# A change to a kernel

A Trainium2 kernel in raw Bass. Each change is traced through the code before it is run; then its result is given, and at the end why.

## The inputs

From the reference program:

~~~python
kernel_name = 'mk_seq_postln_d1_jaxref_r8_22b9d2'
_drawn_inputs = setup_inputs
def setup_inputs(seed: int=0):
    np.random.seed(seed)
    _w = jnp.asarray
    def _L0_attn_setup():
        import jax, jax.numpy as jnp
        import numpy as np
        B, S, E, H = (8, 128, 128, 16)
        EPS = 0.001
        key = jax.random.key(seed)
        ks = jax.random.split(key, 5)
        x = jax.random.normal(ks[0], (B, S, E), dtype=jnp.float32)
        Wq = jax.random.normal(ks[1], (E, E), dtype=jnp.float32) * 0.02
        Wk = jax.random.normal(ks[2], (E, E), dtype=jnp.float32) * 0.02
        Wv = jax.random.normal(ks[3], (E, E), dtype=jnp.float32) * 0.02
        rel_table = jax.random.normal(ks[4], (2 * S - 1, H), dtype=jnp.float32) * 0.02
        gamma = jnp.ones((E,), dtype=jnp.float32)
        beta = jnp.zeros((E,), dtype=jnp.float32)
        return {'x': x, 'Wq': Wq, 'Wk': Wk, 'Wv': Wv, 'rel_table': rel_table, 'gamma': gamma, 'beta': beta}
    _L0_attn_in = _L0_attn_setup()
    def _L0_ffn_setup():
        import jax, jax.numpy as jnp
        import numpy as np
        TOP_K = 4
        key = jax.random.key(seed)
        ks = jax.random.split(key, 5)
        B, T, D = (2, 128, 128)
        P, PD = (32, 32)
        return {'x': jax.random.normal(ks[0], (B, T, D), dtype=jnp.float32), 'hasher_w': jax.random.normal(ks[1], (PD, D), dtype=jnp.float32) * 0.03, 'keys': jax.random.normal(ks[2], (P, PD), dtype=jnp.float32) * 0.1, 'values_down': jax.random.normal(ks[3], (P, D, PD), dtype=jnp.float32) * 0.01, 'values_up': jax.random.normal(ks[4], (P, PD, D), dtype=jnp.float32) * 0.01, 'scale': jnp.full((1,), 0.1, dtype=jnp.float32)}
    _L0_ffn_in = _L0_ffn_setup()
    _d = {'L0_attn_x': _L0_attn_in['x'], 'L0_attn_Wq': _L0_attn_in['Wq'], 'L0_attn_Wk': _L0_attn_in['Wk'], 'L0_attn_Wv': _L0_attn_in['Wv'], 'L0_attn_rel_table': _L0_attn_in['rel_table'], 'L0_attn_gamma': _L0_attn_in['gamma'], 'L0_attn_beta': _L0_attn_in['beta'], 'L0_ffn_hasher_w': _L0_ffn_in['hasher_w'], 'L0_ffn_keys': _L0_ffn_in['keys'], 'L0_ffn_values_down': _L0_ffn_in['values_down'], 'L0_ffn_values_up': _L0_ffn_in['values_up'], 'L0_ffn_scale': _L0_ffn_in['scale']}
    _x0 = _d['L0_attn_x']
    _d['L0_attn_x'] = jax.random.normal(jax.random.fold_in(jax.random.key(seed), 1), (4, 512, 128), dtype=_x0.dtype)
    del _x0
    return _d
def setup_inputs(seed=0):
    import zlib
    import numpy as np
    out = dict(_drawn_inputs(seed))
    spreads = {'L0_attn_gamma': (1.0, 0.2), 'L0_attn_beta': (0.0, 0.1)}
    factors = {'L0_attn_Wq': 8.0,
     'L0_attn_Wk': 8.0,
     'L0_ffn_hasher_w': 42.005,
     'L0_ffn_keys': 41.407,
     'L0_ffn_values_down': 44.173,
     'L0_ffn_values_up': 40.714}
    for name, (base, spread) in spreads.items():
        noise = np.random.default_rng([zlib.crc32(name.encode()), seed]).standard_normal(out[name].shape)
        drawn = base * np.exp(spread * noise) if base else spread * noise
        out[name] = jnp.asarray(drawn.astype(out[name].dtype))
    for name, factor in factors.items():
        out[name] = (out[name] * factor).astype(out[name].dtype)
    return out
~~~

## The kernel

This version passes the check below. Parts that the changes do not touch are left out, as marked.

~~~python
import concourse.bass as bass
from concourse import mybir
from contextlib import ExitStack
def bass_postln_attention_product_key_ffn(nc, x, w_q, w_k, w_v, rel_table, gamma, beta,
                                          hasher_w, keys, values_down, values_up, ffn_scale, out):
    F32, BF16 = mybir.dt.float32, mybir.dt.bfloat16
    ALU, ACT, AX = mybir.AluOpType, mybir.ActivationFunctionType, mybir.AxisListType
    B, S, E = x.shape
    H = rel_table.shape[1]
    D = E // H
    P = 128
    C = S // P
    J = 4
    G = H // J
    U = G * C
    NE, PD = keys.shape
    NJ = P // PD
    FJ = NE // NJ
    PAIRS, HALF_TILE = G // 2, 16
    TOPK = 4
    PARTS = 3
    TERMS = PARTS * PARTS * D
    SHIFT_ROW = TERMS
    SCORE_SCALE = float(E) ** -0.5
    LEAD = 7
    EARLY = (LEAD - 1) * C
    HPB = S // H
    LAST = rel_table.shape[0] - 1
    NWIN = S
# ... lines 30 to 33 left out
    CG = sum(constant_from((g + 1) * J - 1) == 0 for g in range(G))
# ... lines 35 to 38 left out
    with ctx:
# ... lines 40 to 43 left out
        def sem(name):
            return ctx.enter_context(nc.semaphore(name))
        ident, ident_bf = sb("ident", [P, P]), sb("ident_bf", [P, P], BF16)
        minus_half, zeros = sb("minus_half", [P, C]), sb("zeros", [P, NE])
        wq_sb, wk_sb, wv_sb = sb("wq_sb", [P, E]), sb("wk_sb", [P, E]), sb("wv_sb", [P, E])
        gamma_sb, beta_sb = sb("gamma_sb", [P, E]), sb("beta_sb", [P, E])
        hasher_sb, keys_sb, keys_t = sb("hasher_sb", [PD, E]), sb("keys_sb", [NE, PD]), sb("keys_t", [PD, NE])
        sim_w = sb("sim_w", [P, NE])
# ... lines 52 to 55 left out
        rel_t = sb("rel_t", [P, NWIN])
        x_sb = sb("x_sb", [P, B, C, E])
        x_t = sb("x_t", [P, 2, S])
        parts = sb("parts", [P, B, 2, PARTS, S], BF16)
        resid = sb("resid", [P, 2, 2, S])
        v_all = sb("v_all", [P, C, H, B, D])
        v_cur = sb("v_cur", [P, C, H, TILE])
        q_stack, k_stack = sb("q_stack", [P, H, S], BF16), sb("k_stack", [P, H, S], BF16)
        neg_max = sb("neg_max", [P, 2, J * C])
        shift_parts = sb("shift_parts", [P, P // (J * C), J * C], BF16)
# ... lines 66 to 71 left out
        bias_t = sb("bias_t", [P, 2, S])
# ... lines 73 to 79 left out
        sim, top = sb("sim", [P, C, NE]), sb("top", [P, C, 8])
        sdiff, sexp = sb("sdiff", [P, C, NE]), sb("sexp", [P, C, NE])
        above, ties, rank = sb("above", [P, C, NE]), sb("ties", [P, C, NE]), sb("rank", [P, C, NE])
        keep, mask, wexp = sb("keep", [P, C, NE]), sb("mask", [P, C, NE]), sb("wexp", [P, C, NE])
        n_above, wsum, winv, wscale = sb("n_above", [P, C]), sb("wsum", [P, C]), sb("winv", [P, C]), sb("wscale", [P, C])
        w_tok, w_res = sb("w_tok", [P, C, NE]), sb("w_res", [P, C, NE])
        w_parts, w_t = sb("w_parts", [P, C, PARTS, NE], BF16), sb("w_t", [PARTS * NE, S], BF16)
        spread = sb("spread", [PARTS * NE, FJ, NJ, PD], BF16)
# ... lines 88 to 90 left out
        y, y_out = sb("y", [P, C, E]), sb("y_out", [P, C, E])
        st_ps = pb("st_ps", [P, 3, S])
        sm_ps = pb("sm_ps", [P, 2, S])
        ov_ps = pb("ov_ps", [P, S])
        mi_ps = pb("mi_ps", [P, S])
        si_ps = pb("si_ps", [P, S])
        stack_dram = nc.dram_tensor("stack_dram", [B, 2, H, D * PARTS * PARTS, S], BF16, kind="Internal").ap()
        rel_dram = nc.dram_tensor("rel_dram", [NWIN + P // H, H], F32, kind="Internal").ap()
        waits_met = sem("waits_met")
        consts_made, stack_set = sem("consts_made"), sem("stack_set")
        x_loaded = [sem(f"x_loaded{b}") for b in range(B)]
# ... lines 102 to 108 stand in the diff
        parts_written = [sem(f"parts_written{b}") for b in range(B)]
        stack_loaded = [sem(f"stack_loaded{g}") for g in range(G)]
        shift_loaded = [sem(f"shift_loaded{g}") for g in range(G)]
        table_mm, table_copied = sem("table_mm"), sem("table_copied")
        bias_mm, bias_copied, bias_turned, bias_kept = (
            sem("bias_mm"), sem("bias_copied"), sem("bias_turned"), sem("bias_kept"))
        scores_ready, probs_ready, pv_done = sem("scores_ready"), sem("probs_ready"), sem("pv_done")
        sm_ready, max_ready = sem("sm_ready"), sem("max_ready")
        shift_chain, shift_split = sem("shift_chain"), sem("shift_split")
        v_ready, o_copied, rsum_ready = sem("v_ready"), sem("o_copied"), sem("rsum_ready")
        xb_ready = sem("xb_ready")
        misc_ready, misc_done, hidden_made = sem("misc_ready"), sem("misc_done"), sem("hidden_made")
        side_ready, side_done = sem("side_ready"), sem("side_done")
        dve_step, pool_step, act_step = sem("dve_step"), sem("pool_step"), sem("act_step")
        spread_made, w_split, w_chain = sem("spread_made"), sem("w_split"), sem("w_chain")
        tail_spread, tail_copied = sem("tail_spread"), sem("tail_copied")
        tail_made, late_step, late_pool = sem("tail_made"), sem("late_step"), sem("late_pool")
        weighed, tail_weighed = sem("weighed"), sem("tail_weighed")
        y_made, y_stored = sem("y_made"), sem("y_stored")
        def maxima_of(t, u, more):
            if t == 0 and u < C:
                return [divmod(k, C) for k in range(EARLY + u * (C + 1), EARLY + (u + 1) * (C + 1))]
            return [(u + LEAD, c) for c in range(C) if more or u + LEAD < U]
# ... lines 132 to 171 left out
        def down_bank(t, j):
            return st_ps[:, j % 3, :] if t == B else mi_ps[:, :]
        def tail_bank(j):
            return [ov_ps[:, :], sm_ps[:, 0, :], sm_ps[:, 1, :], mi_ps[:, :]][j % 4]
        def score_bank(k):
            return 1 if k == U * J - 1 else k % 3
        def scores_since(k):
            return next(n for n in range(1, 5) if score_bank((k - n) % (U * J)) == score_bank(k))
# ... lines 180 to 182 left out
        POOL_STEPS = ["bias", "aeps", "acentre", "apow", "ascale", "gamma", "resid", "beps", "bcentre", "bpow",
# ... lines 184 to 190 left out
        def pool_at(f, name):
            tail = f == B - 1
            if name in LATE_POOL:
                return f * len(LATE_POOL) + ((LATE_POOL_TAIL if tail else LATE_POOL).index(name) + 1)
# ... lines 195 to 204 stand in the diff
            return t == 0
        def apart(engine):
            engine.sem_inc(waits_met, 1)
        def rounds(engine, round_):
            for t, kind in enumerate(KINDS):
# ... lines 210 to 212 left out
        def _(sp):
            def load_slice(t, g):
                if not is0(t):
                    sp.wait_ge(scores_ready, (t - 1) * (J * U) + J * C * (g + 1))
                    apart(sp)
                for a, stack in enumerate((q_stack, k_stack)):
                    src = stack_dram[t, a, g * J:(g + 1) * J]
                    sp.dma_start(stack[0:TERMS, g * J:(g + 1) * J, :], src.rearrange("h r s -> r h s")) \
                      .then_inc(stack_loaded[g], 16)
            def load_shift(t, g):
                sp.wait_ge(misc_done, shift_job(t, g, is_kept))
                sp.dma_start(q_stack[SHIFT_ROW:SHIFT_ROW + PARTS, g * J:(g + 1) * J, :]
                             .rearrange("i h (c q) -> i (h c) q", c=C), shift_rows[:, :]).then_inc(shift_loaded[g], 16)
            sp.sem_inc(y_stored, 1)
            for b in range(B):
                sp.dma_start(x_sb[:, b], x[b].rearrange("(c p) e -> p c e", p=P)).then_inc(x_loaded[b], 16)
                if b == 0:
                    for dst, src in ((wq_sb, w_q), (wk_sb, w_k), (wv_sb, w_v)):
                        sp.dma_start(dst[:], src).then_inc(proj_loaded, 16)
            sp.dma_start(beta_sb[:], bass.AP(beta.tensor, 0, [[0, P], [1, E]])).then_inc(beta_loaded, 16)
            sp.dma_start(rel_dram[0:LAST + 1, :], rel_table).then_inc(rel_written, 16)
            sp.dma_start(rel_dram[LAST + 1:, :],
                         bass.AP(rel_table.tensor, LAST * H, [[0, NWIN + P // H - LAST - 1], [1, H]])).then_inc(rel_written, 16)
            sp.wait_ge(rel_written, 32)
            sp.dma_start(rel_win[:], bass.AP(rel_dram.tensor, 0, [[H, P], [H * P, NWIN // P], [1, P]])) \
              .then_inc(rel_loaded, 16)
            sp.dma_start(hasher_sb[:], hasher_w).then_inc(keys_loaded, 16)
            sp.dma_start(keys_sb[:], keys).then_inc(keys_loaded, 16)
            def write_parts(b, heads, written):
                for a in range(2):
                    sp.wait_ge(*((first_split, a + 1) if b == 0 else (low_made, split_count(b, a))))
                    rows = stack_dram[b, a, heads].rearrange("h (d i j) s -> (h d) i j s", i=PARTS, j=PARTS)
                    for n in range(PARTS):
                        dst = rows[:, :, n, :] if a == 0 else rows[:, n, :, :]
                        sp.dma_start(dst, parts[heads.start * D:heads.stop * D, b, a]).then_inc(written, 16)
# ... lines 248 to 254 stand in the diff
                load_slice(0, g)
            load_shift(0, 0)
            sp.dma_start(gamma_sb[:], bass.AP(gamma.tensor, 0, [[0, P], [1, E]])).then_inc(rows_loaded, 16)
            sp.dma_start(scale_sb[:], bass.AP(ffn_scale.tensor, 0, [[0, P], [1, 1]])).then_inc(rows_loaded, 16)
            write_parts(1, slice(0, H), parts_written[1])
            sp.dma_start(down_sb[:], values_down.rearrange("n d p -> d n p")).then_inc(experts_loaded, 16)
            sp.dma_start(up_sb[:], values_up.rearrange("(j n) p d -> (n p) j d", j=FJ)).then_inc(experts_loaded, 16)
            def round_(t, attention, experts, more, late):
                if attention:
                    if not is0(t):
                        load_slice(t, G - 1)
                    load_shift(t, 1)
                    for b in [1] if t == 0 else range(2, B) if t == 1 else []:
                        sp.wait_ge(parts_written[b], 2 * PARTS * 16)
                    if more:
                        load_slice(t + 1, 0)
                    load_shift(t, 2)
                    if is0(t):
# ... lines 273 to 285 left out
            def store(f):
                sp.wait_ge(y_made, f + 1)
                apart(sp)
                sp.dma_start(out[f].rearrange("(c p) e -> p c e", p=P), y_out[:]).then_inc(y_stored, 16)
            rounds(sp, round_)
            store(B - 1)
            sp.wait_ge(y_stored, 16 * B + 1)
        @block.gpsimd
        def _(pool):
            def split_shift(t, g):
                n, m = t * G + g, neg_max[:, g % 2, :]
                pool.wait_ge(max_ready, n * (J * C) + J * C)
                if not (is0(t) and g == 0):
                    pool.wait_ge(misc_ready, shift_job(t, g - 1, is_misc) if g else shift_job(t - 1, G - 1, is_misc))
                    apart(pool)
                nc.gpsimd.tensor_copy(shift_parts[:, 0, :], m).then_inc(shift_chain, 1)
                pool.wait_ge(shift_chain, n * 3 + 1)
                nc.gpsimd.tensor_sub(shift_res[:], m, shift_parts[:, 0, :]).then_inc(shift_chain, 1)
                pool.wait_ge(shift_chain, n * 3 + 2)
                apart(pool)
                nc.gpsimd.tensor_copy(shift_parts[:, 1, :], shift_res[:]).then_inc(shift_chain, 1)
                pool.wait_ge(shift_chain, n * 3 + 3)
                nc.gpsimd.tensor_sub(shift_parts[:, 2, :], shift_res[:], shift_parts[:, 1, :]).then_inc(shift_split, 1)
            def fetch_values(t, g):
                if not is0(t):
                    pool.wait_ge(pv_done, (t - 1) * U + C * (g + 1))
                    apart(pool)
                first = HALF_TILE * (g % 2)
                nc.gpsimd.tensor_copy(v_cur[:, :, g * J:(g + 1) * J, first:first + D],
                                      v_all[:, :, g * J:(g + 1) * J, t, :]).then_inc(v_ready, 1)
            def norm(f, k, eps, dst, src, centre=True):
                made, done = (late_step, late_pool) if k == "c" else (dve_step, pool_step)
                m, v, scale = (late_mv, late_veps, late_rstd) if k == "c" else (mv, veps, rstd)
                pool.wait_ge(made, dve_at(f, k + "mv"))
                apart(pool)
                nc.gpsimd.tensor_scalar(v[:], m[:, :, 1], eps, None, ALU.add).then_inc(done, 1)
# ... lines 322 to 348 left out
            def low_parts(b):
                for a in range(2):
                    pool.wait_ge(mid_made, split_count(b, a))
                    nc.gpsimd.tensor_sub(parts[:, b, a, 2, :], resid[:, b % 2, a], parts[:, b, a, 1, :]) \
                        .then_inc(low_made, 1)
            nc.gpsimd.memset(ident[:], 0.0).then_inc(consts_made, 1)
            pool.wait_ge(consts_made, 1)
            nc.gpsimd.affine_select(out=ident[:], in_=ident[:], compare_op=ALU.not_equal, fill=1.0, base=0,
                                    pattern=[[-1, P]], channel_multiplier=1).then_inc(consts_made, 1)
            two_ones = 1.0019378662109375
            pool.wait_ge(consts_made, 2)
            nc.gpsimd.memset(k_stack[64:96].bitcast(F32), two_ones).then_inc(stack_set, 1)
            pool.wait_ge(stack_set, 1)
            nc.gpsimd.memset(v_cur[:], 0.0).then_inc(consts_made, 1)
            nc.gpsimd.memset(minus_half[:], -0.5).then_inc(consts_made, 1)
            nc.gpsimd.memset(zeros[:], 0.0).then_inc(consts_made, 1)
            nc.gpsimd.memset(shift_parts[:], 0.0).then_inc(consts_made, 1)
            pool.wait_ge(consts_made, 6)
            nc.gpsimd.tensor_copy(ident_bf[:], ident[:]).then_inc(consts_made, 1)
            for half in range(2):
                sums = v_cur[:].rearrange("p c (n k j) w -> p c n k j w", n=PAIRS, k=2)[:, :, :, half]
                last = HALF_TILE * half + D
# ... lines 371 to 390 stand in the diff
                if i:
                    pool.wait_ge(spread_made, i)
                nc.gpsimd.tensor_copy(spread[rows], ident[rows, rows].rearrange("r (j n) -> r j n", j=FJ).unsqueeze(3)
                                      .to_broadcast([NE, FJ, NJ, PD])).then_inc(spread_made, 1)
            pool.wait_ge(spread_made, PARTS)
            def round_(t, attention, experts, more, late):
                f = t - 1
                if attention and not is0(t):
                    fetch_values(t, G - 1)
                if experts and attention:
                    pool.wait_ge(misc_done, job(t, f"o{PAIRS - 1}", is_kept))
                    nc.gpsimd.tensor_tensor(z[:].rearrange("p c (h d) -> p c h d", d=D),
                                            attn[:].rearrange("p c (h d) -> p c h d", d=D),
# ... lines 404 to 409 stand in the diff
                    late_norm(t - 2)
                elif experts:
                    norm(f, "a", EPS_ATTENTION, z[:], z[:]).then_inc(pool_step, 1)
                    pool.wait_ge(pool_step, pool_at(f, "ascale"))
                    nc.gpsimd.tensor_tensor(z[:], z[:], gamma_sb[:].unsqueeze(1).to_broadcast([P, C, E]),
                                            ALU.mult).then_inc(pool_step, 1)
                    pool.wait_ge(pool_step, pool_at(f, "gamma"))
                    nc.gpsimd.tensor_tensor(z[:], z[:], x_sb[:, f], ALU.add).then_inc(pool_step, 1)
                    if late:
                        pool.wait_ge(side_done, job(t, f"up{FJ - 1}", is_side))
# ... lines 420 to 425 stand in the diff
                        fetch_values(t + 1, 0)
                if experts:
                    pool.wait_ge(dve_step, dve_at(f, "top"))
                    nc.gpsimd.tensor_tensor(sdiff[:], sim[:], top[:, :, 0:1].to_broadcast([P, C, NE]),
                                            ALU.subtract).then_inc(pool_step, 1)
                if attention:
# ... lines 432 to 437 stand in the diff
                        weigh(f, t, j)
                if attention:
                    if more:
# ... lines 441 to 450 left out
        @block.scalar
        def _(act):
            def copy(dst, src, scale=1.0):
# ... lines 454 to 489 stand in the diff
                copy(turned[:, 0:n, :], made)
                copy(turned[:, n:, :], made[:, n - 1:n, :].to_broadcast([P, H - n, HPB])).then_inc(bias_copied, 1)
            def bias_keep(g):
                act.wait_ge(bias_turned, g - CG + 1)
                copy(bias_v[:, :, g * J:(g + 1) * J].rearrange("p c j b d -> p c (j b d)"),
                     bias_banks(g)[1].rearrange("p (c n) -> p c n", c=C)).then_inc(bias_kept, 1)
            def bias_spread():
# ... lines 497 to 503 stand in the diff
                    act.wait_ge(shift_loaded[(g - 1) % G], 16 * (t if g == 0 else t + 1))
# ... lines 505 to 517 stand in the diff
                n = t * U + u
                act.wait_ge(scores_ready, J * n + j + 1)
                if j == 0 and not (is0(t) and u < 2):
                    act.wait_ge(pv_done, n - 1)
                nc.scalar.activation(probs[:, u % 2, j, :], st_ps[:, score_bank(u * J + j), :], ACT.Exp,
                                     scale=SCORE_SCALE).then_inc(probs_ready, 1)
            def o_copy(t, n, in_round):
                act.wait_ge(pv_done, t * U + 2 * C * (n + 1))
                if not (is0(t) and n == 0):
                    name = f"o{(n - 1) % PAIRS}"
                    act.wait_ge(*((side_ready, job(in_round, name, is_side)) if is_side(name) else
                                  (misc_ready, job(in_round, name, is_misc))))
                copy(o_sb[:], ov_ps[:]).then_inc(o_copied, 1)
            def expert_copy(t, name):
                f = t - 1
                if name == "x1t":
                    act.wait_ge(side_ready, job(t, name, is_side))
                    copy(x1_t[:], si_ps[:]).then_inc(side_done, 1)
                    return
                if name == "sim":
                    act.wait_ge(side_ready, job(t, name, is_side))
                    copy(sim[:].rearrange("p c n -> p (c n)"), si_ps[:, 0:C * NE]).then_inc(side_done, 1)
                    return
                if name == "wt":
                    act.wait_ge(side_ready, job(t, name, is_side))
                    copy(w_t[:], si_bf[0:PARTS * NE, 0:S]).then_inc(side_done, 1)
                elif name in SPREAD:
# ... lines 545 to 548 left out
                    copy(w_rows[:, j], si_ps[:]).then_inc(side_done, 1)
                else:
                    act.wait_ge(misc_ready, job(t, name, is_misc))
                    j = int(name[4:])
                    nc.scalar.activation(tanh_sb[:, j % 3, :], down_bank(t, j), ACT.Tanh, scale=0.5).then_inc(act_step, 1)
            def round_(t, attention, experts, more, late):
                def copies(half):
                    for name in half:
                        if name.startswith("shift") and here(name, attention, experts, more, late):
                            shift_copy(*((t, int(name[5:])) if name != "shift0" else (t + 1, 0)))
                        elif name in ("x1t", "sim", "wt") + SPREAD or name.startswith("down"):
                            if here(name, attention, experts, more, late):
                                expert_copy(t, name)
                for u in range(U):
                    before, behind = JOBS.get(u, ([], []))
# ... lines 564 to 569 stand in the diff
                        o_copy(t, 0, t)
                    copies(before)
                    if u == 7 and experts:
                        act.wait_ge(pool_step, pool_at(t - 1, "sdiff"))
# ... lines 574 to 578 left out
            for n, j in enumerate(TAIL_POOL):
                act.wait_ge(tail_spread, j + 1)
                copy(w_rows[:, j], tail_bank(j)).then_inc(tail_copied, 1)
        @block.vector
# ... lines 583 to 599 stand in the diff
                dve.wait_ge(sm_ready, C * n + c + 1)
                if pos % J == 0 and c == 0 and not (is0(t) and pos // J < 2):
                    dve.wait_ge(shift_split, t * G + pos // J - 1)
                col = (pos % J) * C + c
                nc.vector.tensor_reduce(neg_max[:, g % 2, col:col + 1], sm_ps[:, c % 2, :], AX.X, ALU.max,
                                        negate=True).then_inc(max_ready, 1)
            for k in range(EARLY):
                maximum(0, *divmod(k, C))
            def attend(t, n, in_round):
# ... lines 609 to 611 left out
                else:
                    dve.wait_ge(misc_ready, job(in_round, name, is_misc))
                bank, done = (si_ps, side_done) if is_side(name) else (mi_ps, misc_done)
                o = bank[:].rearrange("p (c j k w) -> p c j k w", c=C, j=J, k=2)
                nc.vector.reciprocal(rsum[:], o[:, :, :, :, D]).then_inc(rsum_ready, 1)
                dve.wait_ge(rsum_ready, t * PAIRS + n + 1)
                for k in range(2):
                    g = 2 * n + k
                    i = nc.vector.tensor_tensor(attn[:, :, g * J * D:(g + 1) * J * D].rearrange("p c (j d) -> p c j d", d=D),
# ... lines 621 to 644 left out
            def hidden(t, j):
                dve.wait_ge(act_step, act_at(t - 1, f"tanh{j}"))
                nc.vector.scalar_tensor_tensor(out=hid[:, j], in0=tanh_sb[:, j % 3, :], scalar=1.0, in1=down_bank(t, j),
                                               op0=ALU.add, op1=ALU.mult).then_inc(hidden_made, 1)
            def tail_norms(f):
# ... lines 650 to 657 left out
                nc.vector.tensor_tensor(z[:].rearrange("p c (h d) -> p c h d", d=D),
                                        attn[:].rearrange("p c (h d) -> p c h d", d=D),
                                        bias_v[:, :, :, f, :], ALU.add).then_inc(tail_made, 1)
# ... lines 661 to 667 left out
                nc.vector.tensor_tensor(z[:], z[:], x_sb[:, f], ALU.add).then_inc(tail_made, 1)
# ... lines 669 to 675 left out
            def expert_steps(t, u, s, attention, late):
# ... lines 677 to 691 left out
                elif at == ((3, 1) if late else (4, 0)):
                    dve.wait_ge(pool_step, pool_at(f, "resid"))
# ... lines 694 to 747 left out
            def late_y(f, in_round):
                dve.wait_ge(side_ready, job(in_round, f"up{FJ - 1}", is_side))
                nc.vector.scalar_tensor_tensor(out=flat(y), in0=flat(x1), scalar=2.0, in1=si_ps[:],
                                               op0=ALU.mult, op1=ALU.add).then_inc(side_done, 1)
# ... lines 752 to 754 left out
            def round_(t, attention, experts, more, late):
                for u in range(U):
                    maxima = maxima_of(t, u, more) if attention else []
                    for s in range(C):
# ... lines 759 to 762 left out
                        if late and attention:
# ... lines 764 to 767 left out
                            elif (u, s) == (4, 3):
# ... lines 769 to 784 left out
                i = nc.vector.tensor_scalar(y_out[:, c, :], y[:, c, :], late_mv[:, c, 0:1], late_rstd[:, c:c + 1],
                                            ALU.subtract, ALU.mult)
            i.then_inc(y_made, 1)
        @block.tensor
# ... lines 789 to 826 stand in the diff
                                 k_stack[0:SHIFT_ROW, h, :], start=True, stop=True).then_inc(sm_ready, 1)
            def scores(t, u, j):
                n, g, kc, k = t * U + u, u // C, u % C, u * J + j
                if j == 0 and kc == 0:
                    pe.wait_ge(shift_loaded[g], 16 * t + 16)
                if not (is0(t) and k < 3):
                    pe.wait_ge(probs_ready, J * n + j + 1 - scores_since(k))
                nc.tensor.matmul(st_ps[:, score_bank(k), :],
                                 k_stack[0:SHIFT_ROW + PARTS, g * J + j, kc * P:(kc + 1) * P],
                                 q_stack[0:SHIFT_ROW + PARTS, g * J + j, :], start=True, stop=True).then_inc(scores_ready, 1)
            def values(t, u):
                n, g, kc = t * U + u, u // C, u % C
                if kc == 0:
                    pe.wait_ge(v_ready, t * G + g + 1)
                    if g % 2 == 0 and not (is0(t) and g == 0):
                        pe.wait_ge(o_copied, t * PAIRS + g // 2)
                pe.wait_ge(probs_ready, J * n + J)
                for j in range(J):
                    i = nc.tensor.matmul(ov_ps[j * TILE:(j + 1) * TILE, :], v_cur[:, kc, g * J + j, :],
                                         probs[:, u % 2, j, :], start=(g % 2 == 0 and kc == 0),
                                         stop=(g % 2 == 1 and kc == C - 1))
                i.then_inc(pv_done, 1)
            def turn(dst, src, idn):
                return nc.tensor.transpose(dst, src, idn)
# ... lines 851 to 865 left out
            def misc(t, name, kind):
# ... lines 867 to 891 left out
                elif name.startswith("shift"):
                    g = int(name[5:])
                    pe.wait_ge(shift_split, (t + 1 if g == 0 else t) * G + g + 1)
# ... lines 895 to 907 left out
                elif name == "wt":
                    pe.wait_ge(w_split, f + 1)
                    pe.wait_ge(spread_made, PARTS)
                    for c in range(C):
                        i = turn(si_bf[0:PARTS * NE, c * P:(c + 1) * P], w_parts[:, c].rearrange("p i n -> p (i n)"),
                                 ident_bf[:])
                elif name in SPREAD:
# ... lines 915 to 924 left out
                return nc.tensor.matmul(bank, spread[:, j].rearrange("r n p -> r (n p)"), w_t[:], start=True, stop=True)
            early = [divmod(k, C) for k in range(EARLY)]
            def early_maxima(n, most=J * C + 2):
# ... lines 928 to 964 stand in the diff
                        h = g * J + j
                        window = bass.AP(rel_t, S - 1 - HPB * h + (P // H) * kc, [[pitch, P], [HPB, n], [-1, HPB]])
                        i = nc.tensor.matmul(bias_banks(g)[0][j * TILE:(j + 1) * TILE, 0:n * HPB],
# ... lines 968 to 987 stand in the diff
                    for name in half:
                        if here(name, *kind):
                            misc(t, name, kind)
                for u in range(U):
# ... lines 992 to 1042 left out
~~~

## The check

Each version is built for the chip and then run in the instruction-level simulator with its race detector on. The run must end, and the outputs must be finite and agree with the reference within bounds. A version can fail by a data race, a semaphore race, a deadlock, NaN or inf, wrong values, a read of memory that it has not written, or a refusal by the build. The simulator fills memory that was never written with NaN and refuses most reads of bytes that still belong to an earlier tile.

## Change 1, to the kernel above

~~~diff
--- before.py
+++ after.py
@@ -102,7 +102,8 @@
         proj_loaded, rows_loaded, beta_loaded = sem("proj_loaded"), sem("rows_loaded"), sem("beta_loaded")
         rel_written, rel_loaded = sem("rel_written"), sem("rel_loaded")
         keys_loaded, experts_loaded = sem("keys_loaded"), sem("experts_loaded")
-        prep_mm, prep_copied, resid_made = sem("prep_mm"), sem("prep_copied"), sem("resid_made")
+        x_turned, q_made, k_made, v_made = sem("x_turned"), sem("q_made"), sem("k_made"), sem("v_made")
+        xt_copied, v_copied, lead_made, resid_made = sem("xt_copied"), sem("v_copied"), sem("lead_made"), sem("resid_made")
         first_mid, first_split, mid_made, low_made = sem("first_mid"), sem("first_split"), sem("mid_made"), sem("low_made")
         last_copied, last_resid = sem("last_copied"), sem("last_resid")
         first_written = sem("first_written")
@@ -195,10 +196,15 @@
             return f * len(POOL_STEPS) + ((POOL_TAIL if tail else POOL_STEPS).index(name) + 1)
         def act_at(f, name):
             return f * len(ACT_STEPS) + (ACT_STEPS.index(name) + 1)
-        def prep_banks(b):
-            return [(st_ps[:, 0, :], st_ps[:, 1, :], st_ps[:, 2, :]), (ov_ps[:, :], mi_ps[:, :], si_ps[:, :])][b % 2]
+        def turned_bank(b):
+            return ov_ps[:, :] if b % 2 else st_ps[:, 0, :]
+        def projected_bank(b, a):
+            return [(st_ps[:, 1, :], st_ps[:, 2, :]), (mi_ps[:, :], si_ps[:, :]), (mi_ps[:, :], si_ps[:, :]),
+                    (ov_ps[:, :], si_ps[:, :])][b][a]
         def bias_banks(g):
-            return [(st_ps[:, 0, :], st_ps[:, 2, :]), (st_ps[:, 1, :], st_ps[:, 0, :])][(g - CG) % 2]
+            return [(st_ps[:, 2, :], st_ps[:, 0, :]), (st_ps[:, 1, :], st_ps[:, 2, :])][g - CG]
+        def late_count(b, a):
+            return 2 * (b - 2) + a + 1
         def split_count(b, a):
             return 2 * (b - 1) + a + 1
         def is0(t):
@@ -248,7 +254,10 @@
             write_parts(0, slice(0, J), first_written)
             sp.wait_ge(first_written, 2 * PARTS * 16)
             sp.wait_ge(stack_set, 1)
-            load_slice(0, 0)
+            for first in range(0, J, 2):
+                for a, stack in enumerate((q_stack, k_stack)):
+                    sp.dma_start(stack[0:TERMS, first:first + 2, :],
+                                 stack_dram[0, a, first:first + 2].rearrange("h r s -> r h s")).then_inc(stack_loaded[0], 16)
             write_parts(0, slice(J, H), parts_written[0])
             sp.wait_ge(parts_written[0], 2 * PARTS * 16)
             for g in range(1, G):
@@ -371,20 +380,24 @@
                 for n in range(PAIRS):
                     i = nc.gpsimd.memset(sums[:, :, n, :, last:last + 1], 1.0)
             i.then_inc(consts_made, 1)
-            pool.wait_ge(beta_loaded, 16)
-            for b in range(B):
-                pool.wait_ge(prep_mm, 4 * b + 1)
-                nc.gpsimd.tensor_tensor(x_sb[:, b], x_sb[:, b], beta_sb[:].unsqueeze(1).to_broadcast([P, C, E]),
-                                        ALU.add).then_inc(xb_ready, 1)
-                if b >= 2:
-                    low_parts(b - 1)
+            def late_resid(b):
+                for a in range(2):
+                    pool.wait_ge(last_copied, late_count(b, a))
+                    nc.gpsimd.tensor_sub(resid[:, b % 2, a], resid[:, b % 2, a], parts[:, b, a, 0, :]) \
+                        .then_inc(last_resid, 1)
+            def add_beta():
+                pool.wait_ge(beta_loaded, 16)
+                pool.wait_ge(x_turned, B)
+                for b in range(B):
+                    nc.gpsimd.tensor_tensor(x_sb[:, b], x_sb[:, b], beta_sb[:].unsqueeze(1).to_broadcast([P, C, E]),
+                                            ALU.add).then_inc(xb_ready, 1)
+            low_parts(1)
+            pool.wait_ge(v_copied, 1)
             for g in range(G):
                 fetch_values(0, g)
-            for a in range(2):
-                pool.wait_ge(last_copied, a + 1)
-                nc.gpsimd.tensor_sub(resid[:, 1, a], resid[:, 1, a], parts[:, B - 1, a, 0, :]).then_inc(last_resid, 1)
+            late_resid(2)
             split_shift(0, 0)
-            low_parts(B - 1)
+            late_resid(3)
             for i in range(PARTS):
                 rows = slice(i * NE, (i + 1) * NE)
                 pool.wait_ge(consts_made, 8)
@@ -404,6 +417,8 @@
                                             bias_v[:, :, :, f, :], ALU.add).then_inc(pool_step, 1)
                 if attention:
                     split_shift(t, 1)
+                if is0(t):
+                    low_parts(2)
                 if experts and not attention:
                     norm(f, "a", EPS_ATTENTION, None, None, centre=False)
                     norm(f, "b", EPS_LN, None, None, centre=False)
@@ -420,6 +435,8 @@
                     norm(f, "b", EPS_LN, x1[:], z[:]).then_inc(pool_step, 1)
                 if attention:
                     split_shift(t, 2)
+                    if is0(t):
+                        low_parts(3)
                     if late:
                         late_norm(t - 2)
                     if more:
@@ -432,6 +449,8 @@
                     if more:
                         fetch_values(t + 1, 1)
                     split_shift(t, 3)
+                if is0(t):
+                    add_beta()
                 if experts:
                     split_weights(f)
                     for j in range(FJ // 2) if attention else TAIL_POOL:
@@ -454,36 +473,39 @@
                 return nc.scalar.activation(dst, src, ACT.Copy, scale=scale)
             def middle_parts(b):
                 for a in range(2):
-                    act.wait_ge(*((last_resid, a + 1) if b == B - 1 else (resid_made, 2 * b + a + 1)))
+                    act.wait_ge(*((last_resid, late_count(b, a)) if b >= 2 else (resid_made, 2 * b + a + 1)))
                     copy(parts[:, b, a, 1, :], resid[:, b % 2, a]).then_inc(mid_made if b else first_mid, 1)
-            for b in range(B):
-                turned, q_made, k_made = prep_banks(b)
-                act.wait_ge(prep_mm, 4 * b + 1)
-                copy(x_t[:, b % 2, :], turned).then_inc(prep_copied, 1)
+            def turned_copy(b):
+                act.wait_ge(x_turned, b + 1)
+                copy(x_t[:, b % 2, :], turned_bank(b)).then_inc(xt_copied, 1)
+            def leading_part(b, a):
+                act.wait_ge(k_made if a else q_made, b + 1)
+                copy(parts[:, b, a, 0, :], projected_bank(b, a)).then_inc(lead_made, 1)
                 if b >= 2:
-                    middle_parts(b - 1)
-                for a, made in enumerate((q_made, k_made)):
-                    act.wait_ge(prep_mm, 4 * b + 2 + a)
-                    copy(parts[:, b, a, 0, :], made).then_inc(prep_copied, 1)
-                    if b == B - 1:
-                        act.wait_ge(low_made, split_count(b - 2, a))
-                        copy(resid[:, 1, a], made).then_inc(last_copied, 1)
-                if b == 0:
-                    middle_parts(0)
-                act.wait_ge(prep_mm, 4 * b + 4)
+                    act.wait_ge(*((first_split, a + 1) if b == 2 else (low_made, split_count(1, a))))
+                    copy(resid[:, b % 2, a], projected_bank(b, a)).then_inc(last_copied, 1)
+            def values_copy(b):
+                act.wait_ge(v_made, b + 1)
                 copy(v_all[:, :, :, b, :].rearrange("p c h d -> p (c h) d"),
-                     turned.rearrange("p (n d) -> p n d", d=D)).then_inc(prep_copied, 1)
+                     turned_bank(b).rearrange("p (n d) -> p n d", d=D)).then_inc(v_copied, 1)
+            turned_copy(0)
+            leading_part(0, 0)
+            leading_part(0, 1)
+            middle_parts(0)
+            values_copy(0)
+            turned_copy(1)
+            leading_part(1, 0)
+            leading_part(1, 1)
+            values_copy(1)
+            turned_copy(2)
+            middle_parts(1)
+            values_copy(2)
+            turned_copy(3)
+            values_copy(3)
             act.wait_ge(table_mm, 1)
             copy(rel_t[:], st_ps[:, 0, :]).then_inc(table_copied, 1)
-            act.wait_ge(table_mm, 2)
-            copy(keys_t[:], st_ps[0:PD, 1, 0:NE]).then_inc(table_copied, 1)
-            act.wait_ge(table_mm, 3)
-            copy(sim_w[:], st_ps[:, 2, 0:NE]).then_inc(table_copied, 1)
-            middle_parts(B - 1)
             def bias_copy(g):
                 act.wait_ge(bias_mm, g - CG + 2)
-                if g >= CG + 2:
-                    act.wait_ge(bias_turned, g - CG - 1)
                 n = constant_from((g + 1) * J - 1) + 1
                 turned = bias_t[:, g % 2, :].rearrange("p (a r) -> p r a", r=H)
                 made = bias_banks(g)[0][:, 0:n * HPB].rearrange("p (r a) -> p r a", r=n)
@@ -497,7 +519,7 @@
                 act.wait_ge(bias_mm, 1)
                 n = CG * J * B * D
                 copy(bias_v[:, :, 0:CG * J].rearrange("p c h b d -> p c (h b d)"),
-                     st_ps[:, 2, 0:n].unsqueeze(1).to_broadcast([P, C, n])).then_inc(bias_kept, 1)
+                     st_ps[:, 1, 0:n].unsqueeze(1).to_broadcast([P, C, n])).then_inc(bias_kept, 1)
             def shift_copy(t, g):
                 act.wait_ge(misc_ready, shift_job(t, g, is_misc))
                 if not (is0(t) and g == 0):
@@ -505,13 +527,18 @@
                 copy(shift_rows[:, :], mi_bf[0:PARTS * J * C, 0:P]).then_inc(misc_done, 1)
             mi_bf, si_bf = mi_ps[:, :].bitcast(BF16), si_ps[:, :].bitcast(BF16)
             bias_spread()
-            for g in range(CG, G):
-                bias_copy(g)
-                if g == CG:
-                    shift_copy(0, 0)
-                if g > CG:
-                    bias_keep(g - 1)
-            bias_keep(G - 1)
+            bias_copy(CG)
+            act.wait_ge(table_mm, 2)
+            copy(keys_t[:], st_ps[0:PD, 0, 0:NE]).then_inc(table_copied, 1)
+            act.wait_ge(table_mm, 3)
+            copy(sim_w[:], st_ps[:, 0, 0:NE]).then_inc(table_copied, 1)
+            for b in range(2, B):
+                for a in range(2):
+                    leading_part(b, a)
+            shift_copy(0, 0)
+            bias_keep(CG)
+            bias_copy(CG + 1)
+            bias_keep(CG + 1)
             act.wait_ge(rows_loaded, 32)
             copy(half_scale[:], scale_sb[:], 0.5).then_inc(table_copied, 1)
             def exp(t, u, j):
@@ -564,6 +591,8 @@
                     if attention:
                         for j in range(J - 1):
                             exp(t, u, j)
+                    if is0(t) and u in (1, 3):
+                        middle_parts(2 + u // 2)
                     if u == 0 and experts:
                         o_copy(t - 1, PAIRS - 1, t - 1)
                     if u == 2 * C and attention:
@@ -583,17 +612,15 @@
         def _(dve):
             def resids(b):
                 for a in range(2):
-                    dve.wait_ge(prep_copied, 4 * b + 2 + a)
-                    if b >= 2:
-                        dve.wait_ge(first_split, a + 1)
-                    nc.vector.tensor_sub(resid[:, b % 2, a], prep_banks(b)[1 + a], parts[:, b, a, 0, :]) \
+                    dve.wait_ge(lead_made, 2 * b + a + 1)
+                    nc.vector.tensor_sub(resid[:, b % 2, a], projected_bank(b, a), parts[:, b, a, 0, :]) \
                         .then_inc(resid_made, 1)
                 if b == 0:
                     for a in range(2):
                         dve.wait_ge(first_mid, a + 1)
                         nc.vector.tensor_sub(parts[:, b, a, 2, :], resid[:, 0, a], parts[:, b, a, 1, :]) \
                             .then_inc(first_split, 1)
-            for b in range(B - 1):
+            for b in range(2):
                 resids(b)
             def maximum(t, pos, c):
                 n, g = t * U + pos, (pos // J) % G
@@ -789,38 +816,41 @@
         def _(pe):
             mi_bf, si_bf = mi_ps[:, :].bitcast(BF16), si_ps[:, :].bitcast(BF16)
             pitch = rel_t[:, :].ap[0][0]
-            def prep(b):
+            def turn_x(b):
                 if b == 0:
                     pe.wait_ge(consts_made, 2)
                 pe.wait_ge(x_loaded[b], 16)
                 if b >= 2:
-                    pe.wait_ge(prep_copied, 4 * (b - 2) + 4)
-                    pe.wait_ge(resid_made, 2 * (b - 2) + 2)
-                turned, q_made, k_made = prep_banks(b)
+                    pe.wait_ge(v_copied, b - 1)
                 for c in range(C):
-                    i = nc.tensor.transpose(turned[:, c * P:(c + 1) * P], x_sb[:, b, c, :], ident[:])
-                i.then_inc(prep_mm, 1)
-                if b == B - 1:
-                    early_maxima(2)
+                    i = nc.tensor.transpose(turned_bank(b)[:, c * P:(c + 1) * P], x_sb[:, b, c, :], ident[:])
+                i.then_inc(x_turned, 1)
+            def project(b, a):
+                pe.wait_ge(xt_copied, b + 1)
                 if b == 0:
                     pe.wait_ge(proj_loaded, 48)
-                pe.wait_ge(prep_copied, 4 * b + 1)
+                elif b == 2:
+                    pe.wait_ge(lead_made, 3 + a)
+                    pe.wait_ge(resid_made, 3 + a)
+                elif b == 3:
+                    pe.wait_ge(*((last_copied, late_count(2, 1)) if a else (v_copied, B)))
+                nc.tensor.matmul(projected_bank(b, a), (wk_sb if a else wq_sb)[:], x_t[:, b % 2, :],
+                                 start=True, stop=True).then_inc(k_made if a else q_made, 1)
+            def project_values(b):
+                pe.wait_ge(xt_copied, b + 1)
                 xt = x_t[:, b % 2, :]
-                nc.tensor.matmul(q_made, wq_sb[:], xt, start=True, stop=True).then_inc(prep_mm, 1)
-                if b == B - 1:
-                    early_maxima(1)
-                nc.tensor.matmul(k_made, wk_sb[:], xt, start=True, stop=True).then_inc(prep_mm, 1)
-                if b == B - 1:
-                    early_maxima(1)
                 for c in range(C):
-                    i = nc.tensor.matmul(turned[:, c * P:(c + 1) * P], xt[:, c * P:(c + 1) * P],
+                    i = nc.tensor.matmul(turned_bank(b)[:, c * P:(c + 1) * P], xt[:, c * P:(c + 1) * P],
                                          wv_sb[:], start=True, stop=True)
-                i.then_inc(prep_mm, 1)
+                i.then_inc(v_made, 1)
             def maximum_scores(t, pos, c):
                 n, h = t * U + pos, pos % U
                 k = C * n + c
                 if pos % J == 0 and c == 0:
-                    pe.wait_ge(stack_loaded[pos // J % G], 32 * (t + pos // U) + 32)
+                    g, b = pos // J % G, t + pos // U
+                    pe.wait_ge(stack_loaded[g], 32 * (b + 1) + (32 if g == 0 and b else 0))
+                elif k == 2 * C:
+                    pe.wait_ge(stack_loaded[0], 64)
                 if not (is0(t) and pos == 0 and c < 2):
                     pe.wait_ge(max_ready, k - 1)
                 nc.tensor.matmul(sm_ps[:, c % 2, :], q_stack[0:SHIFT_ROW, h, c * P:(c + 1) * P],
@@ -928,37 +958,29 @@
                 for _ in range(n):
                     if early and EARLY - len(early) < most:
                         maximum_scores(0, *early.pop(0))
-            for b in range(B):
-                prep(b)
-            early_maxima(2)
+            for b in range(2):
+                turn_x(b)
+                project(b, 0)
+                project(b, 1)
+                project_values(b)
+            for b in range(2, B):
+                turn_x(b)
+                project_values(b)
             pe.wait_ge(rel_loaded, 16)
-            pe.wait_ge(prep_copied, 4 * (B - 1) + 4)
-            pe.wait_ge(resid_made, 2 * (B - 2) + 2)
+            pe.wait_ge(v_copied, 3)
             for n in range(NWIN // P):
                 i = turn(st_ps[:, 0, n * P:(n + 1) * P], rel_win[:, n, :], ident[:])
             i.then_inc(table_mm, 1)
-            pe.wait_ge(keys_loaded, 32)
-            early_maxima(1)
-            turn(st_ps[0:PD, 1, 0:NE], keys_sb[:], ident[0:NE, 0:NE]).then_inc(table_mm, 1)
-            early_maxima(1)
-            pe.wait_ge(table_copied, 2)
-            nc.tensor.matmul(st_ps[:, 2, 0:NE], hasher_sb[:], keys_t[:], start=True, stop=True).then_inc(table_mm, 1)
-            pe.wait_ge(table_copied, 3)
+            pe.wait_ge(table_copied, 1)
+            pe.wait_ge(v_copied, B)
+            pe.wait_ge(resid_made, 1)
             for kc in range(C):
-                i = nc.tensor.matmul(st_ps[:, 2, 0:CG * J * B * D], rel_t[:, LAST:LAST + P],
+                i = nc.tensor.matmul(st_ps[:, 1, 0:CG * J * B * D], rel_t[:, LAST:LAST + P],
                                      v_all[:, kc, 0:CG * J].rearrange("p h b d -> p (h b d)"),
                                      start=(kc == 0), stop=(kc == C - 1))
-                early_maxima(1 + kc % 2)
             i.then_inc(bias_mm, 1)
-            def bias_turn(g):
-                pe.wait_ge(bias_copied, g - CG + 1)
-                pe.wait_ge(bias_kept, g - CG + 1) if g == CG else pe.wait_ge(bias_copied, 2)
-                for c in range(C):
-                    i = turn(bias_banks(g)[1][:, c * P:(c + 1) * P], bias_t[:, g % 2, c * P:(c + 1) * P], ident[:])
-                i.then_inc(bias_turned, 1)
-            for g in range(CG, G):
-                if g >= CG + 2:
-                    pe.wait_ge(bias_copied, g - CG - 1)
+            def bias_product(g, maxima_each, most):
+                pe.wait_ge(*((resid_made, 2) if g == CG else (bias_kept, 1)))
                 n = constant_from((g + 1) * J - 1) + 1
                 for kc in range(C):
                     for j in range(J):
@@ -968,20 +990,36 @@
                                              v_all[:, kc, h].rearrange("p b d -> p (b d)"), window, start=(kc == 0), stop=(kc == C - 1))
                     if kc == C - 1:
                         i.then_inc(bias_mm, 1)
-                    early_maxima(1, J * C + 2 if g == CG else EARLY)
-                if g == CG:
-                    early_maxima(EARLY)
-                    pe.wait_ge(last_copied, 2)
-                    pe.wait_ge(consts_made, 8)
-                    pe.wait_ge(shift_split, 1)
-                    turn(mi_bf[:, 0:P], shift_parts[:].rearrange("p i n -> p (i n)"), ident_bf[:]) \
-                        .then_inc(misc_ready, 1)
-                if g > CG:
-                    bias_turn(g - 1)
-                    early_maxima(2, EARLY)
-            bias_turn(G - 1)
+                    early_maxima(maxima_each, most)
+            def bias_turn(g):
+                pe.wait_ge(bias_copied, g - CG + 1)
+                pe.wait_ge(*((table_copied, 3) if g == CG else (bias_copied, 1)))
+                for c in range(C):
+                    i = turn(bias_banks(g)[1][:, c * P:(c + 1) * P], bias_t[:, g % 2, c * P:(c + 1) * P], ident[:])
+                i.then_inc(bias_turned, 1)
+            BEFORE_SHIFT = J * C + 2
+            bias_product(CG, 1, BEFORE_SHIFT)
+            pe.wait_ge(keys_loaded, 32)
+            turn(st_ps[0:PD, 0, 0:NE], keys_sb[:], ident[0:NE, 0:NE]).then_inc(table_mm, 1)
+            early_maxima(2, BEFORE_SHIFT)
+            pe.wait_ge(table_copied, 2)
+            nc.tensor.matmul(st_ps[:, 0, 0:NE], hasher_sb[:], keys_t[:], start=True, stop=True).then_inc(table_mm, 1)
+            for b in range(2, B):
+                for a in range(2):
+                    project(b, a)
+                    early_maxima(2, BEFORE_SHIFT)
+            early_maxima(EARLY, BEFORE_SHIFT)
+            pe.wait_ge(last_copied, late_count(2, 0))
+            pe.wait_ge(consts_made, 8)
+            pe.wait_ge(shift_split, 1)
+            turn(mi_bf[:, 0:P], shift_parts[:].rearrange("p i n -> p (i n)"), ident_bf[:]).then_inc(misc_ready, 1)
+            bias_turn(CG)
+            bias_product(CG + 1, 1, EARLY)
+            early_maxima(1, EARLY)
+            bias_turn(CG + 1)
             early_maxima(EARLY, EARLY)
-            pe.wait_ge(bias_kept, G - CG + 1)
+            pe.wait_ge(last_copied, late_count(3, 1))
+            pe.wait_ge(bias_kept, 3)
             def round_(t, attention, experts, more, late):
                 kind = (attention, experts, more, late)
                 def jobs(half):
~~~

### Trace

1. Diff, in order.
 - `prep_mm`, `prep_copied` are replaced by `x_turned`, `q_made`, `k_made`, `v_made`, `xt_copied`, `v_copied`, `lead_made`.
 - `prep_banks` is replaced by `turned_bank` and `projected_bank`; `bias_banks` changes; `late_count` is added.
 - SP: `load_slice(0, 0)` becomes four DMAs of two heads each, all on `stack_loaded[0]`.
 - Pool: the beta add moves to late in round 0; `late_resid` serves batches 2 and 3; `low_parts(2)` and `low_parts(3)` move into round 0.
 - ScalarE: preparation is split up, Q/K parts of batches 2 and 3 come after the bias copy, and `middle_parts(2)`, `middle_parts(3)` run in round 0.
 - VectorE: `resids` only for batches 0 and 1.
 - TensorE: new `turn_x`, `project`, `project_values`, new waits in `maximum_scores`, reordered bias products and turns.

2. Banks during preparation. Batch 0 turns in st0, projects to st1 and st2; batch 1 uses ov, mi, si. `turn_x(2)` overwrites st0 after `v_copied >= 1`, and `turn_x(3)` overwrites ov after `v_copied >= 2`. `project_values(b)` overwrites the turned bank only after `xt_copied >= b+1`. `project(2, a)` waits `lead_made` and `resid_made >= 3+a`, which are batch 1's copy and subtraction of the same bank. `project(3, 0)` writes ov after `v_copied >= 4`; `project(3, 1)` writes si after `last_copied >= 2`, the last read of batch 2's K. These close.

3. Is `x_t` overwritten early? `turned_copy(2)` writes slot 0 after ScalarE has passed `v_made >= 1` in `values_copy(0)`. PE matmuls complete in program order, so batch 0's Q, K and V products are done. `turned_copy(3)` has `v_made >= 2` behind it likewise. Batches 2 and 3 stay in the two slots until their late projections. Closed.

4. `resid` slots. Batch 2's copy into slot 0 waits `first_split >= a+1`, DVE's last read. Batch 3's copy into slot 1 waits `low_made >= split_count(1, a) = a+1`, Pool's last read for batch 1. `late_resid(b)` waits `last_copied` 1,2 then 3,4, and `middle_parts` waits `last_resid` 1,2 then 3,4. `low_parts(2)` waits `mid_made` 3,4, and `low_parts(3)` waits 5,6. The counts agree.

5. st banks for table and bias. `bias_banks` has two entries indexed by `g - CG`, so two groups, `CG = 2`.
 - The table goes to st0 after `v_copied >= 3`.
 - The constant product goes to st1 after `v_copied >= 4` and `resid_made >= 1`. ScalarE's read of st1 precedes `values_copy(3)`.
 - `bias_product(CG)` goes to st2 after `resid_made >= 2`.
 - Keys and `sim_w` use st0 after `table_copied` 1 and 2.
 - `bias_turn(CG)` uses st0 after `table_copied >= 3`.
 - `bias_product(CG+1)` uses st1 after `bias_kept >= 1`.
 - `bias_turn(CG+1)` uses st2 after its own `bias_copied >= 2`.
 All ordered.

6. Can this order deadlock? `EARLY = 24`, `BEFORE_SHIFT = 18`. Pool's `split_shift(0, 0)` needs `max_ready >= 16`, available from 18 early maxima. Before it, `late_resid(2)` needs ScalarE's batch 2 copies, whose projections on PE depend on table, bias and stack loads, none of which wait for that Pool step. The shift turn needs `last_copied >= 1` and `shift_split >= 1`, both reachable. ScalarE runs batch 3's copies before `shift_copy(0, 0)`; these need `low_made` 1 and 2, Pool's first work. SP's `write_parts(1)` follows `load_shift(0, 0)`, which needs that copy. No cycle among the printed lines.

7. Pool's beta add now waits `x_turned >= 4` and is placed after `split_shift(0, 3)`. Pool's residual additions of `x_sb` are in later rounds, each behind Pool's own wait on `pool_step` for the gamma step, which comes after the beta add. The VectorE tail's wait for it is in left-out lines.

8. The stack load. SP issues, without a wait between them:
 `for first in range(0, J, 2): for a, stack in enumerate((q_stack, k_stack)): ... .then_inc(stack_loaded[0], 16)`.
 These are q heads 0:2, k heads 0:2, q heads 2:4, k heads 2:4: four increments of 16, total 64.
 PE's first maximum (`pos=0, c=0`) has `g=0, b=0` and waits `32 * 1 + 0 = 32`. At `k == 2*C = 8`, the first block of head 2, it waits 64. Later, batch 1 waits `32*2+32 = 96`, which is 64 plus the two new loads; batch 3 waits 160. The totals are right.

9. Does 32 identify the first pair? The four DMAs are in flight together on one semaphore. The Trainium skill's DMA page states that completion is not FIFO per issuing engine, and that where two in-flight DMAs share a semaphore, a wait below the total can pass on a later DMA's engine increments before the earlier one has landed. For example, 16 from q 2:4 plus 16 from k 2:4 meet 32, or a mixture such as 12+10+6+4. Then `maximum_scores(0, 0, 0)` reads `q_stack[0:SHIFT_ROW, 0, ...]` and `k_stack[0:SHIFT_ROW, 0, :]` while their DMAs may still be writing.

10. Does another line order it? Before the loop SP waits `first_written >= 96` and `stack_set >= 1`, both about the sources and the memset. Between the second and third DMA stands no wait. PE has no other wait tied to the loads: `max_ready` is skipped for `pos == 0 and c < 2`. The 64 wait comes only eight maxima later. This stays open.

11. Contrast with the other DMA waits. `proj_loaded` 48, `rel_written` 32, `keys_loaded` 32, `first_written` 96 and `parts_written[0]` 96 each equal everything issued so far. Later `load_slice(t, g)` calls first wait `scores_ready`, which follows PE's passing of the earlier threshold. Only the new 32 is a partial count of DMAs in flight.

12. Weighing. Banks, residual slots and counts elsewhere close, and no deadlock shows. The open fault is the wait of 32 out of 64 possible increments, present on every schedule as a structural property, because nothing orders the second pair's increments behind that wait. The underlying read would also be unordered with the load, but the detector's direct object is a wait that different increments can meet. The forecast is a semaphore race on `stack_loaded[0]`, with a data race on `q_stack`/`k_stack` as the next likeliest report.

Verdict before the run: it fails with a semaphore race (chance of passing: 10 in 100).

### Result

The version failed with a semaphore race.

~~~text
SemaphoreRace: PE (I-2640) waits for semaphore $133 stack_loaded0 >= 32, which can be met by SP (I-77) (incremented it to 16), SP (I-78) (incremented it to 32) and also by SP (I-79) (incremented it to 48), SP (I-80) (incremented it to 64): on hardware the wait may pass after either.
~~~

## Trying a fix

Steps 8 to 10 found this fault. The message's SP I-77 and I-78 are the first q/k pair, I-79 and I-80 the second; all four increment stack_loaded0, and PE I-2640 waits for 32. Each pair needs its own count, which keeps the split load.

~~~diff
--- before.py
+++ after.py
@@ -107,5 +107,5 @@
         first_mid, first_split, mid_made, low_made = sem("first_mid"), sem("first_split"), sem("mid_made"), sem("low_made")
         last_copied, last_resid = sem("last_copied"), sem("last_resid")
-        first_written = sem("first_written")
+        first_written, pair_loaded = sem("first_written"), sem("pair_loaded")
         parts_written = [sem(f"parts_written{b}") for b in range(B)]
         stack_loaded = [sem(f"stack_loaded{g}") for g in range(G)]
@@ -258,5 +258,6 @@
                 for a, stack in enumerate((q_stack, k_stack)):
                     sp.dma_start(stack[0:TERMS, first:first + 2, :],
-                                 stack_dram[0, a, first:first + 2].rearrange("h r s -> r h s")).then_inc(stack_loaded[0], 16)
+                                 stack_dram[0, a, first:first + 2].rearrange("h r s -> r h s")) \
+                      .then_inc(stack_loaded[0] if first else pair_loaded, 16)
             write_parts(0, slice(J, H), parts_written[0])
             sp.wait_ge(parts_written[0], 2 * PARTS * 16)
@@ -849,7 +850,7 @@
                 if pos % J == 0 and c == 0:
                     g, b = pos // J % G, t + pos // U
-                    pe.wait_ge(stack_loaded[g], 32 * (b + 1) + (32 if g == 0 and b else 0))
+                    pe.wait_ge(*((stack_loaded[g], 32 * (b + 1)) if g or b else (pair_loaded, 32)))
                 elif k == 2 * C:
-                    pe.wait_ge(stack_loaded[0], 64)
+                    pe.wait_ge(stack_loaded[0], 32)
                 if not (is0(t) and pos == 0 and c < 2):
                     pe.wait_ge(max_ready, k - 1)
~~~

pair_loaded receives exactly 32 from the first pair. stack_loaded[0] receives 32 from the second pair and 32 per later batch, so waits of 32 and then 32 * (b + 1) are full counts; later loads follow scores_ready, hence PE's earlier waits. The risks are one more semaphore, a wait on stack_loaded[0] in a left-out line, and a second fault that the first one hid. The printed banks and slots close, so a pass is likely. Chance of passing: 86 in 100.

The patched version passed the check.

The pass confirms that separate counts for the two pairs cure the race: 32 on `pair_loaded` is now a full count, and so is 32 on `stack_loaded[0]`. The split load is kept, no added order shows, and what is given up is one more semaphore. The pass also settles the forecast's doubt about a second fault, as far as the check sees; the patched version was not run on a chip.

## Why change 1 failed

The deciding rule comes from the Trainium skill's DMA page: DMAs in flight together that share a semaphore can fill each other's count, since completion is not FIFO per issuing engine. In the kernel before the change, `load_slice(0, 0)` issued only two DMAs, so 32 was the whole count.

A chip could be harmed: `maximum_scores` could read heads 0 and 1 before their rows landed. By the page's rule 72 rows use k = 12 engines, so the sequencer writes 4 at once per DMA, 16 over the four (not run).

The trace in hindsight. Steps 8 to 10 decided it, and they hold. The result settles what step 10 left open. The data race that step 9 describes and step 12 ranked next, on heads 0:2 of `q_stack` and `k_stack`, has the same cause; the patched version does not have it, since the waits on `pair_loaded` and `stack_loaded[0]` are full counts. Step 5 took CG = 2 from the two entries of `bias_banks`, as the body of `constant_from` is left out. Step 7 left VectorE's tail wait for the beta add to left-out lines, and the patched version does not change that part.

To carry over. When one DMA load is split into several so that a consumer can start early, compare each wait with the sum of all increments on that semaphore that are ordered neither after the wait nor after the increments that the wait counts. A wait for less than that sum does not say which piece has landed.
